# A change to a kernel

A Trainium2 kernel in raw Bass. Each change is traced through the code before it is run; then its result is given, and at the end why.

## The inputs

The reference program's inputs, by name, type and shape:

~~~text
x: float32 [32, 64, 1024]
cond_512: float32 [32, 128]
L0_cond_weights: float32 [4, 64, 64, 3]
L0_cond_biases: float32 [4, 64]
L0_cond_mod_w: float32 [4, 64, 128]
L0_cond_mod_b: float32 [4, 64]
L0_ffn_A: float32 [8, 16, 1024]
L0_ffn_B: float32 [8, 1024, 16]
L0_ffn_Wr: float32 [8, 1024]
L0_ffn_br: float32 [8]
L1_cond_weights: float32 [4, 64, 64, 3]
L1_cond_biases: float32 [4, 64]
L1_cond_mod_w: float32 [4, 64, 128]
L1_cond_mod_b: float32 [4, 64]
L1_ffn_gate: float32 [8, 16]
L1_ffn_kernel: float32 [1024, 1024]
L1_ffn_bias: float32 [1024]
L1_ffn_lora_A: float32 [16, 32, 1024]
L1_ffn_lora_B: float32 [16, 1024, 32]
L1_ffn_lora_A_shared: float32 [32, 1024]
L1_ffn_lora_B_shared: float32 [1024, 32]
L2_cond_weights: float32 [4, 64, 64, 3]
L2_cond_biases: float32 [4, 64]
L2_cond_mod_w: float32 [4, 64, 128]
L2_cond_mod_b: float32 [4, 64]
L2_ffn_base_W: float32 [1024, 1024]
L2_ffn_gate_W: float32 [28, 1024]
L2_ffn_lora_A: float32 [28, 8, 1024]
L2_ffn_lora_B: float32 [28, 1024, 8]
L3_cond_weights: float32 [4, 64, 64, 3]
L3_cond_biases: float32 [4, 64]
L3_cond_mod_w: float32 [4, 64, 128]
L3_cond_mod_b: float32 [4, 64]
L3_ffn_W: float32 [1024, 1024]
L3_ffn_b: float32 [1024]
L3_ffn_A: float32 [1024, 32]
L3_ffn_Bmat: float32 [32, 1024]
L3_ffn_LiMEs: float32 [8, 32]
~~~

## The kernel

This version passes the check below. Parts that the changes do not touch are left out, as marked.

~~~python
from contextlib import ExitStack
import concourse.bass as bass
from concourse import mybir
F32 = mybir.dt.float32
F32R = mybir.dt.float32r
U32 = mybir.dt.uint32
ACT = mybir.ActivationFunctionType
ALU = mybir.AluOpType
AX_X = mybir.AxisListType.X
RMAX = bass.bass_isa.ReduceOp.max
ds = bass.ds
LAYERS = 4
P = 128
B, C, L = 32, 64, 1024
M = L // 2
PAIRS = B // 2
GROUPS = PAIRS // 2
KB = L // P
STYLE = 128
TAPS = 3
CONV_SCALE = 1.0 / float((C * TAPS ** 2) ** 0.5)
DEMOD_EPS = 1e-8
S0, G1, G2, G3, DS, CB, BT1, BT2, BT3, BX = range(10)
NMOD = 10
WIN = 4
EDGE_OPS = 10
EDGE_GROUPS = ((0, 4), (4, 12), (16, 16))
EDGE_SETS = len(EDGE_GROUPS)
# ... lines 29 to 32 left out
PROJ_W = (136, 64, 252, 32)
Z_OPS = (5, 0, 16, 0)
def build(nc, a, out):
    ctx = ExitStack()
    with ctx:
        def sb(name, shape, dt=F32, stack=ctx):
            return stack.enter_context(nc.sbuf_tensor(name, shape, dt))
        def sem(name):
            return ctx.enter_context(nc.semaphore(name))
        def f(t):
            return t.bitcast(F32)
# ... lines 44 to 77 left out
        with ExitStack() as area:
# ... lines 79 to 81 left out
            newton = sb("newton", [P, 4, B], stack=area)
# ... lines 83 to 96 left out
        ident = sb("ident", [P, P])
# ... lines 98 to 108 left out
        bias_col = sb("bias_col", [P, 4])
# ... lines 110 to 119 left out
        s_all = sb("s_all", [P, 4, B])
        s_sq = sb("s_sq", [P, 4, B])
        d_all = sb("d_all", [P, 4, B])
        bias_v = sb("bias_v", [P, 2, B])
        mods = sb("mods", [P, NMOD, B])
        up_bias = sb("up_bias", [P, B, 12])
        mods_pair = sb("mods_pair", [P, 2, NMOD, 2])
# ... lines 127 to 141 left out
        with ExitStack() as area:
            proj_0 = sb("proj_0", [P, KB, PROJ_W[0]], stack=area)
            y_f = sb("y_f", [P, KB, P], stack=area)
# ... lines 145 to 154 left out
        tail_hi = sb("tail_hi", [P, 2, L], F32R)
        tail_lo = sb("tail_lo", [P, 2, L], F32R)
        proj_raw = sb("proj_raw", [P, KB, C])
        tail_raw = sb("tail_raw", [C + 1, L])
        z_sb = sb("z_sb", [P, 256])
        z_small = sb("z_small", [P, 160])
# ... lines 161 to 163 left out
        router_b = sb("router_b", [P, 8])
# ... lines 165 to 176 left out
        ps = ctx.enter_context(nc.psum_tensor("ps", [P, 8, 512], F32))
# ... lines 178 to 199 left out
        def smp(l, k, q):
            return 2 * (PAIRS * l + k) + q + 1
        def edge_count(l, g, step):
            return EDGE_OPS * (EDGE_SETS * l + g) + step
# ... lines 204 to 229 left out
        def sp_load_x(sp, l, k):
# ... lines 231 to 240 left out
        def pool_load_edge(gp, l, g):
            first, count = EDGE_GROUPS[g]
            if g > 0:
                gp.wait_ge(s["mods_ready"], l + 1)
            if not (l == 0 and g == 0):
                gp.wait_ge(s["dve_e"], edge_count(l, g - 1, 2))
# ... lines 247 to 251 left out
            for q in range(2):
                gp.wait_ge(stored[q], 16 * (GROUPS * (l - 1) + (first + count) // 4 + 1))
# ... lines 254 to 259 left out
        def sp_shift_filter(sp, l, k, samples=(0, 1)):
            for q in samples:
                sp.wait_ge(s["dve_k"], smp(l, k, q))
                t = f(filt[q][:])
                sp.dma_start(t[0:C, 1:WIN, :, 1, :], t[C:P, 0:WIN - 1, :, 0, :]).then_inc(filt_shifted[q], 16)
                sp.dma_start(t[C:P, :, :, 1, :], t[0:C, :, :, 0, :]).then_inc(filt_shifted[q], 16)
        def load_residual(sp, l, i, j):
            sp.wait_ge(stored[j], 16 * (i + GROUPS * l + 1))
            sp.dma_start(x_res[:, j, :], (x_rows if l == 0 else xs_rows)[2 * i + j]).then_inc(res_loaded[j], 16)
        def store_x(sp, l, i, j):
            sp.wait_ge(s["dve_o"], pid(l, 2 * i + j) + 2)
            sp.dma_start(xs_rows[2 * i + j], (x_out if l == 0 else x_res)[:, j, :]).then_inc(stored[j], 16)
        def sp_step(sp, l, i, j, more, load_next):
# ... lines 273 to 284 left out
            if more and l > 0:
                sp_shift_filter(sp, l, n + 2)
            if l == 1 and j == 1 and more:
                load_mixed_b(sp, i + 1)
            store_x(sp, l, i, j)
# ... lines 290 to 295 stand in the diff
            sp_load_x(sp, l + 1, 1)
            sp_shift_filter(sp, l + 1, 0)
            store_x(sp, l, i, 1)
            sp_load_x(sp, l + 1, 2)
            sp_shift_filter(sp, l + 1, 1)
        def act_root(act, l):
            act.wait_ge(s["var_ready"], l + 1)
            nc.scalar.activation(std[:], var[:], ACT.Sqrt).then_inc(s["std_ready"], 1)
        def act_filter_in(act, l, k, par):
            act.wait_ge(s["dve_mp"], pid(l, k) + 1)
            if not (l == 0 and is_zero(k)):
                act.wait_ge(s["pe_b"], pid(l, k))
            for q in range(2):
                nc.scalar.activation(gu_hi[:, q], down_T[:], ACT.Copy,
                                     scale=mods_pair[:, par, G3, q:q + 1]).then_inc(s["act_g"], 1)
        def act_halves(act, l, k, par):
            act.wait_ge(s["pe_b"], pid(l, k) + 1)
            for q in range(2):
                nc.scalar.activation(fb_hi[:, q], halves_ps[:, q], ACT.Copy,
                                     scale=mods_pair[:, par, G2, q:q + 1]).then_inc(s["act_b"], 1)
        def act_split_x(act, l, k, par):
            act.wait_ge(s["x_loaded"], 32 * (pid(l, k) + 1))
            if not (l == 0 and is_zero(k)):
                act.wait_ge(s["pe_p"], smp(l, k - 1, 1))
            for q in range(2):
                nc.scalar.activation(x_hi[:, q, 1:M + 1], x_part(l, q), ACT.Copy,
                                     scale=mods_pair[:, par, S0, q:q + 1]).then_inc(s["act_x"], 1)
        def x_part(l, q):
            return x_in[:, q] if l > 0 else x_nat[:, q, 0:L - 1:2]
        def act_first(act, l, k, q, par):
            act.wait_ge(s["pe_p"], smp(l, k, q))
            nc.scalar.activation(xp_hi[:, q, 1:M + 1], ps[:, 3 + 2 * q, :], ACT.Identity,
                                 bias=mods_pair[:, par, BX, q:q + 1]).then_inc(s["act_p"], 1)
        def act_filter(act, l, k, par, samples=(0, 1)):
            act.wait_ge(s["pe_k"], pid(l, k) + 1)
            for q in samples:
                if not (l == 0 and is_zero(k)):
                    act.wait_ge(s["pe_y"], smp(l, k - 1, q))
                nc.scalar.activation(filt[q][:, :, 0, 0, :], filter_ps[:, q], ACT.Copy,
                                     scale=mods_pair[:, par, G1, q:q + 1]).then_inc(s["act_k"], 1)
        def act_y(act, l, k, q, par):
            act.wait_ge(s["pe_y"], smp(l, k, q))
            nc.scalar.activation(y_nat[q][:], ps[:, 6 + q, :], ACT.Identity, bias=mods_pair[:, par, CB, q:q + 1],
                                 scale=mods_pair[:, par, DS, q:q + 1]).then_inc(s["act_y"], 1)
        def act_split_y(act, l, k):
            for q in range(2):
                src = ps[:, 3 + 2 * q, :].rearrange("p (b c) -> p b c", c=C)
                act.wait_ge(s["pe_t"], smp(l, k, q))
                if l > 0:
                    nc.scalar.activation(y_hi[:, :, C * q:C * q + C], src, ACT.Copy).then_inc(s["act_t"], 1)
                if l == 0:
                    nc.scalar.activation(y_f[:, :, C * q:C * q + C], src, ACT.Copy).then_inc(s["act_f"], 1)
        def whole_y(n, q):
            return smp(0, n, q)
# ... lines 350 to 365 left out
        def act_step(act, l, i, j, more, one_more):
# ... lines 367 to 382 left out
            if l == 2:
                act_route(act, l, n)
            if more:
                for q in range(2):
                    act_first(act, l, n + 2, q, j)
                act_filter(act, l, n + 2, j)
# ... lines 389 to 417 stand in the diff
            act_split_x(act, m, 0, 0)
# ... lines 419 to 439 stand in the diff
        links = [0]
        def link(dve, ins):
            links[0] += 1
            ins.then_inc(s["chain"], 1)
            dve.wait_ge(s["chain"], links[0])
        def tap(t, i, k):
            return t[:, i, :].rearrange("p (c k) -> p c k", k=TAPS)[:, :, k]
        def dve_prep_sq(dve, l):
            v = nc.vector
            dve.wait_ge(*cond_loaded(l))
            link(dve, v.tensor_tensor(wsq_tmp, w_nat[0:C], w_nat[0:C], ALU.mult))
            v.tensor_reduce(wsq_nat[:].rearrange("p i c -> p (i c)"),
                            wsq_tmp.rearrange("p i (c k) -> p (i c) k", k=TAPS), AX_X, ALU.add).then_inc(s["sq_forms"], 1)
        def dve_prep_forms(dve, l):
# ... lines 454 to 466 left out
        def dve_prep_blurred(dve, l):
# ... lines 468 to 511 left out
        def act_prep_modw(act, l):
            act.wait_ge(s["modw_T"], l + 1)
            copy_modw(act_copy, l).then_inc(s["modw_out"], 1)
        def act_prep_conv(act, l):
            if l == 0:
                act.wait_ge(s["cleared"], 1)
            act.wait_ge(s["forms_T"], l + 1)
            copy_conv(act_copy).then_inc(s["forms_hi"], 1)
        def dve_prep_lower(dve, l):
# ... lines 521 to 525 left out
            last.then_inc(s["forms_out"], 1)
        def dve_prep_s(dve, l):
            v = nc.vector
            dve.wait_ge(s["s_pe"], l + 1)
            for c in range(4):
                last = v.tensor_scalar(s_all[:, c], ps[:, 4, B * c:B * c + B], mod_b_col[:, c:c + 1], None, ALU.add)
            link(dve, last)
            v.tensor_tensor(s_sq[:], s_all[:], s_all[:], ALU.mult).then_inc(s["sq_ready"], 1)
        def dve_prep_var(dve, l):
            v = nc.vector
# ... lines 536 to 541 stand in the diff
            link(dve, v.reciprocal(d_all[:], std[:]))
            link(dve, v.tensor_tensor(newton[:], d_all[:], d_all[:], ALU.mult))
# ... lines 544 to 562 stand in the diff
            dve.wait_ge(s["bias_pe"], 2 * l + 1)
            link(dve, v.tensor_tensor(bias_v[:, 0], bias_cols[0], mods[:, G3], ALU.mult))
            v.tensor_tensor(bias_v[:, 0], bias_v[:, 0], mods[:, BT3], ALU.add).then_inc(s["bias_in"], 1)
        def dve_prep_bias_out(dve, l):
            v = nc.vector
# ... lines 568 to 579 stand in the diff
            nc.vector.tensor_copy(mods_pair[:, par], mods[:, :, ds(2 * k, 2)]).then_inc(s["dve_mp"], 1)
            dve.wait_ge(s["dve_mp"], pid(l, k) + 1)
        def dve_filter_in(dve, l, k, par):
            for q in range(2):
                dve.wait_ge(s["act_g"], smp(l, k, q))
                nc.vector.scalar_tensor_tensor(gu_lo[:, q], down_T[:], mods_pair[:, par, G3, q:q + 1], f(gu_hi[:, q]),
                                               ALU.mult, ALU.subtract).then_inc(s["dve_g"], 1)
        def dve_halves(dve, l, k, par):
            dve.wait_ge(s["act_b"], smp(l, k, 1))
            for q in range(2):
                nc.vector.scalar_tensor_tensor(fb_lo[:, q], halves_ps[:, q], mods_pair[:, par, G2, q:q + 1], f(fb_hi[:, q]),
                                               ALU.mult, ALU.subtract).then_inc(s["dve_b"], 1)
        def dve_split_x(dve, l, k, par, samples=(0, 1)):
            for q in samples:
                dve.wait_ge(s["act_x"], smp(l, k, q))
                nc.vector.scalar_tensor_tensor(x_lo[:, q, 1:M + 1], x_part(l, q), mods_pair[:, par, S0, q:q + 1],
                                               f(x_hi[:, q, 1:M + 1]), ALU.mult, ALU.subtract).then_inc(s["dve_x"], 1)
        def dve_first(dve, l, k, q, par):
            dve.wait_ge(s["act_p"], smp(l, k, q))
            nc.vector.scalar_tensor_tensor(xp_lo[:, q, 1:M + 1], ps[:, 3 + 2 * q, :], mods_pair[:, par, BX, q:q + 1],
                                           f(xp_hi[:, q, 1:M + 1]), ALU.add, ALU.subtract).then_inc(s["dve_l"], 1)
# ... lines 601 to 603 left out
            nc.vector.tensor_copy(xp_lo[0:C, q:q + 1, 1:M + 2:M], f(end_lo[:, b])).then_inc(s["dve_p"], 1)
        def dve_filter(dve, l, k, par, samples=(0, 1)):
            dve.wait_ge(s["act_k"], smp(l, k, samples[-1]))
            for q in samples:
                nc.vector.scalar_tensor_tensor(filt[q][:, :, 1, 0, :], filter_ps[:, q],
                                               mods_pair[:, par, G1, q:q + 1], f(filt[q][:, :, 0, 0, :]),
                                               ALU.mult, ALU.subtract).then_inc(s["dve_k"], 1)
        def dve_y(dve, l, g, k, q, par):
            dve.wait_ge(s["act_y"], smp(l, k, q))
            dve.wait_ge(s["dve_e"], edge_count(l, g, EDGE_OPS))
            ends = y_nat[q][:].rearrange("p (a b) -> p a b", b=2)[:, 0:M // 2:M // 2 - 1, :]
            nc.vector.tensor_copy(ends.unsqueeze(1), e_y[:, ds(2 * k + q, 1)]).then_inc(s["dve_y"], 1)
        def dve_edge(dve, l, g, stage_no):
# ... lines 617 to 620 left out
            def done(ins, step, wait=True):
                ins.then_inc(s["dve_e"], 1)
                if wait:
                    dve.wait_ge(s["dve_e"], edge_count(l, g, step))
# ... lines 625 to 640 left out
            bank, rows, src_w, dst, mul, add = {
# ... lines 642 to 662 left out
        def dve_y_lower(dve, l, n):
            for q in range(2):
                c = slice(C * q, C * q + C)
                dve.wait_ge(s["act_t"], smp(l - 1, n, q))
                src = ps[:, 3 + 2 * q, :].rearrange("p (b c) -> p b c", c=C)
                nc.vector.tensor_tensor(y_lo[:, :, c], src, f(y_hi[:, :, c]), ALU.subtract).then_inc(s["dve_t"], 1)
        def dve_add(dve, l, i, j):
# ... lines 670 to 704 left out
        def dve_step(dve, l, i, j, more, one_more, g_next=None, g_y=None):
# ... lines 706 to 735 left out
            if more:
                dve_first(dve, l, n + 2, 0, j)
                if edges:
                    dve_edge(dve, l, g_next, 3)
                dve_first(dve, l, n + 2, 1, j)
                dve_filter(dve, l, n + 2, j)
            if edges:
                dve_edge(dve, l, g_next, 4)
            dve_tail_in(dve, l, n)
# ... lines 745 to 789 stand in the diff
            dve_halves(dve, m, 0, 0)
            dve_edge(dve, m, 0, 2)
# ... lines 792 to 815 stand in the diff
        def mm3(out, st, mv, first, last, **kw):
            for t, (x0, x1) in enumerate(((0, 0), (1, 0), (0, 1))):
                ins = nc.tensor.matmul(out, st[x0], mv[x1], start=first and t == 0, stop=last and t == 2, **kw)
            return ins
        def pe_prep_modw(pe, l):
            tr = nc.tensor.transpose
# ... lines 822 to 833 left out
        def pe_prep_conv(pe, l):
            tr = nc.tensor.transpose
# ... lines 836 to 852 left out
        def pe_prep_norms(pe, l):
            pe.wait_ge(s["sq_ready"], l + 1)
            for c in range(4):
                last = nc.tensor.matmul(ps[:, 4, B * (4 + c):B * (5 + c)], wsq_T[:, c].rearrange("p h c -> p (h c)"), s_sq[0:C, c],
                                        start=True, stop=True)
            last.then_inc(s["d_pe"], 1)
        def pe_prep_bias(pe, l, step):
            mm = nc.tensor.matmul
# ... lines 861 to 872 left out
        def pe_edge(pe, l, g, stage_no):
            mm = nc.tensor.matmul
# ... lines 875 to 882 left out
            else:
                bank, rows, st, src, width = {
# ... lines 885 to 894 left out
        def pe_halves(pe, l, k):
            pe.wait_ge(s["dve_g"], smp(l, k, 1))
            for t in range(2):
                last = mm3(halves_ps[:, :, t:t + TAPS, :], [m[:, t].rearrange("p h c -> p (h c)") for m in (mid_hi, mid_lo)],
                           [g[:] for g in (gu_hi, gu_lo)], t == 0, True, skip_group_check=True)
            last.then_inc(s["pe_b"], 1)
        def pe_first(pe, l, k, q):
            pe.wait_ge(s["dve_x"], smp(l, k, q))
            for w in range(2):
                last = mm3(ps[:, 3 + 2 * q, :], [t[:, w] for t in (first_hi, first_lo)],
                           [x[:, q, w:w + M] for x in (x_hi, x_lo)], w == 0, w == 1)
            last.then_inc(s["pe_p"], 1)
        def pe_filter(pe, l, k):
            pe.wait_ge(s["dve_b"], smp(l, k, 1))
            for n, (b0, u0) in enumerate(((1, 0), (0, 0), (1, 1), (0, 1), (1, 2))):
                last = mm3(filter_ps[:, :, u0:u0 + 2, :], [t[:, n:n + 2].rearrange("p t c -> p (t c)") for t in (up_hi, up_lo)],
                           [t[:, :, b0:b0 + 3:2, :] for t in (fb_hi, fb_lo)], n == 0, True, skip_group_check=True)
            last.then_inc(s["pe_k"], 1)
# ... lines 913 to 920 left out
        def pe_transpose_y(pe, l, k, one_more, samples=(0, 1)):
# ... lines 922 to 960 left out
        def pe_step(pe, l, i, j, more, one_more, g_next=None):
# ... lines 962 to 983 left out
            if one_more:
                pe.wait_ge(s["act_y"], smp(l, n + 1, 1))
# ... lines 986 to 994 left out
            if edges:
                pe.wait_ge(s["dve_e"], edge_count(l, g_next, 6))
# ... lines 997 to 1002 left out
            if edges:
                pe.wait_ge(s["dve_e"], edge_count(l, g_next, EDGE_OPS))
            pe_tail(pe, l, i, j)
        def pe_enter(pe, m, between):
            pe.wait_ge(s["mods_ready"], m + 1)
            pe_edge(pe, m, 0, 1)
            pe.wait_ge(s["dve_e"], edge_count(m, 0, 4))
# ... lines 1010 to 1015 left out
            pe.wait_ge(s["dve_e"], edge_count(m, 0, 6))
            pe_filter(pe, m, 0)
            pe_edge(pe, m, 0, 4)
        def pe_drain_0(pe):
            l, m, i, n = 0, 1, GROUPS - 1, PAIRS - 2
            pe_transpose_y(pe, l, n, True)
            pe_conv(pe, l, n + 1, 0)
            pe_prep_modw(pe, m)
            pe.wait_ge(s["act_f"], whole_y(n, 1))
            pe.wait_ge(s["dve_o"], pid(l, n) + 1)
# ... lines 1026 to 1044 stand in the diff
                return
            m, i, n = l + 1, GROUPS - 1, PAIRS - 2
            pe_transpose_y(pe, l, n, True)
            pe_conv(pe, l, n + 1, 0)
            pe_prep_modw(pe, m)
# ... lines 1050 to 1052 left out
            pe.wait_ge(s["act_y"], smp(l, n + 1, 1))
# ... lines 1054 to 1061 left out
            pe.wait_ge(s["forms_out"], m + 1)
            pe_transpose_y(pe, l, n + 1, False)
            pe_prep_bias(pe, m, 0)
            pe_prep_bias(pe, m, 1)
            pe.wait_ge(s["dve_t"], smp(l - 1, n + 1, 1))
            pe_project(pe, l, i, 1)
            pe.wait_ge(s["dve_o"], pid(l, n + 1) + 1)
            pe_ffn(pe, l, n + 1, 0)
            pe_enter(pe, m, lambda: pe_project_T(pe, l, i, 1))
            pe_ffn(pe, l, n + 1, 1)
# ... lines 1072 to 1077 stand in the diff
            pe.wait_ge(s["dve_e"], edge_count(m, 0, EDGE_OPS))
            pe_conv(pe, m, 0, 1)
# ... lines 1080 to 1086 stand in the diff
        def kb_cols(t, kb):
            return t[:, (kb // 2) * 2 * P + kb % 2:(kb // 2 + 1) * 2 * P:2]
        def natural(t):
            return t.rearrange("p (h m) -> p m h", h=2)
        def raw_count(l, t):
            return 16 * (2 * (l - 2) + t // 4 + 1)
        def ffn_load(act, l):
# ... lines 1094 to 1107 left out
            if l == 2:
                act.wait_ge(s["narrow_pe"], 2)
                for q in range(2):
                    act.wait_ge(stored[q], 16 * (GROUPS + 1))
# ... lines 1112 to 1131 left out
        shared_a = nat_b[0:32].rearrange("p o c -> p (o c)")[:, 768:768 + L]
# ... lines 1133 to 1165 left out
        def narrow_parts(l):
# ... lines 1167 to 1179 left out
            if l in (0, 2):
                for blk, rows in ((0, P),) if l == 0 else ((0, P), (1, 96)):
                    for half in range(2):
                        hi, lo = (natural(t[0:rows, blk])[:, 256 * half:256 * half + 256] for t in (tail_hi, tail_lo))
                        bank = (7, 5)[half] if l == 0 else WIDE_BANKS[2 * blk + half]
                        parts.append((hi, lo, ps[0:rows, bank, :].rearrange("p (m h) -> p m h", h=2)))
            return parts[4:] + parts[:4] if l == 2 else parts
        WIDE_BANKS = (3, 5, 0, 1)
# ... lines 1188 to 1210 left out
        def pe_narrow_0(pe):
            tr = nc.tensor.transpose
# ... lines 1213 to 1220 left out
        def pe_narrow(pe, l, half):
            if l != 2:
                return
            tr = nc.tensor.transpose
# ... lines 1225 to 1227 left out
            for r in range(4 * half, 4 * half + 4):
                bank = WIDE_BANKS[r % 4]
# ... lines 1230 to 1238 left out
                else:
                    blk, rows = ((0, P), (1, 96))[r // 2]
# ... lines 1241 to 1290 left out
        def act_turn_w(act, g, ob, j):
            act.wait_ge(s["wide_pe"], turned(3, g))
            nc.scalar.activation(kernel_half(w_hi, ob, j), w_turned, ACT.Copy).then_inc(s["raw_act"], 1)
        def dve_turn_w(dve, g, ob, j):
            dve.wait_ge(s["raw_act"], part_count(3, g))
            nc.vector.tensor_tensor(kernel_half(w_lo, ob, j), w_turned, f(kernel_half(w_hi, ob, j)),
                                    ALU.subtract).then_inc(s["raw_dve"], 1)
# ... lines 1298 to 1317 left out
                return
            for n in range(WIDE_PARTS[l]):
                dve_part(dve, l, NARROW_PARTS[l] + n, wide_part(l, n))
        def pe_shared(pe):
# ... lines 1322 to 1357 stand in the diff
                              allow_slow_non_contiguous=True).then_inc(s["gate_loaded"], 16)
        def load_adapters(sp):
            sp.dma_start(mix_in[0][:], w(1, "ffn_lora_A").rearrange("n (c r) d -> c n (r d)", c=8)).then_inc(mix_loaded[0], 16)
            sp.dma_start(mix_in[1][:], w(1, "ffn_lora_B").rearrange("n (c o) r -> c n (o r)", c=8)).then_inc(mix_loaded[1], 16)
        def gate_prep(dve):
            v = nc.vector
            link(dve, v.tensor_reduce(gate_own[:], ident[:].rearrange("p (c n) -> p c n", c=8), AX_X, ALU.add))
            dve.wait_ge(s["gate_loaded"], 8 * 16)
            v.tensor_tensor(gate_mat[:], gate_rep[:].unsqueeze(1).to_broadcast([P, 8, GROUPS]),
                            gate_own[:].unsqueeze(2).to_broadcast([P, 8, GROUPS]), ALU.mult).then_inc(s["gate_ready"], 1)
# ... lines 1368 to 1379 left out
        def mix_act(act, t):
# ... lines 1381 to 1386 left out
            nc.scalar.activation(dst, src, ACT.Copy).then_inc(s["mix_act"], 1)
# ... lines 1388 to 1394 left out
        def load_mixed_a(sp, g):
# ... lines 1396 to 1399 left out
            sp.dma_start(proj_raw[:, :, 0:32], mixed_a_dram[g].rearrange("p (k r) -> p k r", r=32)).then_inc(s["adapt_loaded"], 16)
        def load_mixed_b(sp, g):
# ... lines 1402 to 1405 left out
            sp.dma_start(tail_raw[0:32, :], mixed_b_dram[g]).then_inc(s["mixed_loaded"], 16)
        def split_adapter_act(act, g):
            act.wait_ge(s["adapt_loaded"], 16 * g + 16)
            act.wait_ge(s["pe_zt"], pid(1, 2 * g))
            nc.scalar.activation(proj_hi[:, :, 0:32], proj_raw[:, :, 0:32], ACT.Copy).then_inc(s["adapt_act"], 1)
        def split_adapter_dve(dve, g):
            dve.wait_ge(s["adapt_act"], g + 1)
            nc.vector.tensor_tensor(proj_hi[:, :, C:C + 32], proj_raw[:, :, 0:32], f(proj_hi[:, :, 0:32]),
                                    ALU.subtract).then_inc(s["adapt_dve"], 1)
# ... lines 1415 to 1424 left out
        def split_mixed_dve(dve, g):
            dve.wait_ge(s["mixed_act"], g + 1)
            for h in range(2):
                last = nc.vector.tensor_tensor(mixed_rows(tail_lo, h, False), mixed_rows(tail_raw, h, True),
                                               f(mixed_rows(tail_hi, h, False)), ALU.subtract)
            last.then_inc(s["mixed_dve"], 1)
# ... lines 1431 to 1433 left out
        def act_route(act, l, n):
            if l == 0:
                act.wait_ge(s["dve_z"], zc(l, n, 2))
                nc.scalar.activation(z_small[:, 16:24], z_small[:, 0:8], ACT.Exp, bias=z_small[:, 8:9],
                                     accum_out=z_small[:, 9:10]).then_inc(s["act_z"], 1)
            if l == 2:
                act.wait_ge(s["dve_z"], zc(l, n, 3))
                nc.scalar.activation(z_small[:, 41:42], z_small[:, 40:41], ACT.Exp).then_inc(s["act_z"], 1)
        def act_tail_in(act, l, n):
            act.wait_ge(s["pe_zt"], pid(l, n) + 1)
            if l == 3:
                act.wait_ge(s["dve_zt"], pid(l, n))
                nc.scalar.activation(z_sb[0:32, 0:P], ps[32:C, 0, 0:P], ACT.Copy)
                nc.scalar.activation(h_part[:, ds(P * n, P)], ps[C:C + 16, 0, 0:P], ACT.Copy).then_inc(s["act_zt"], 1)
                return
# ... lines 1449 to 1455 stand in the diff
                dve.wait_ge(s["dve_z"], zc(l, n, step))
            if l in (1, 3):
# ... lines 1458 to 1470 stand in the diff
                diff, e2, den, p1, p2, apart = (z_small[:, c:c + 1] for c in range(40, 46))
                above, equal, seen, keep = (z_small[:, c:c + 28] for c in (48, 76, 104, 132))
                v.tensor_copy(lg, ps[:, 6, 224:252]).then_inc(s["dve_z"], 1)
                done(v.max(z_small[:, 32:40], ps[:, 6, 224:252]), 2)
                done(v.tensor_tensor(diff, second, first, ALU.subtract), 3)
                done(v.tensor_scalar(above, lg, second, None, ALU.is_gt), 4)
                done(v.tensor_scalar(equal, lg, second, None, ALU.is_equal), 5)
# ... lines 1478 to 1481 left out
                dve.wait_ge(s["act_z"], PAIRS + n + 1)
# ... lines 1483 to 1491 left out
        def dve_tail_in(dve, l, n):
            v = nc.vector
            dve.wait_ge(s["act_zt"], pid(l, n) + 1)
            if l == 3:
                for c in range(3):
                    last = v.tensor_tensor(zt_nat[32 * c:32 * c + 32, ds(P * n, P)], ps[0:32, 0, 0:P], z_sb[0:32, 0:P], ALU.add)
                last.then_inc(s["dve_zt"], 1)
                return
# ... lines 1500 to 1510 stand in the diff
                    pe.wait_ge(s["adapt_dve"], i + 1)
                for kb in range(KB):
                    last = mm3(ps[0:C, 6, 0:P], [proj_hi[:, kb, 0:C], proj_hi[:, kb, C:2 * C]],
                               [t[:, kb] for t in (y_hi, y_lo)], kb == 0, kb == KB - 1)
                last.then_inc(s["pe_zt"], 1)
            if l == 2:
                for kb in range(KB):
# ... lines 1518 to 1526 left out
        def pe_project_T(pe, l, i, j):
# ... lines 1528 to 1534 left out
        def pe_tail(pe, l, i, j):
# ... lines 1536 to 1539 left out
            for h in range(2):
                cols = slice(M * h, M * h + M)
                rows = (P,) if l == 0 else (65,) if l == 1 else (P, 96)
# ... lines 1543 to 1705 left out
        def final_dve(dve):
# ... lines 1707 to 1761 left out
            def add(p):
# ... lines 1763 to 1797 left out
        def final_pe(pe):
            mm = nc.tensor.matmul
# ... lines 1800 to 2021 left out
            dve.sem_inc(s["kernel_dve"], 1)
# ... lines 2023 to 2125 left out
~~~

## The check

Each version is built for the chip and then run in the instruction-level simulator with its race detector on. The run must end, and the outputs must be finite and agree with the reference within bounds. A version can fail by a data race, a semaphore race, a deadlock, NaN or inf, wrong values, a read of memory that it has not written, or a refusal by the build. The simulator fills memory that was never written with NaN and refuses most reads of bytes that still belong to an earlier tile.

## Change 1, to the kernel above

~~~diff
--- before.py
+++ after.py
@@ -290,6 +290,16 @@
         def sp_drain(sp, l):
             i = GROUPS - 1
             load_residual(sp, l, i, 0)
+            if l == 0:
+                load_residual(sp, l, i, 1)
+                sp_load_x(sp, 1, 0)
+                store_x(sp, l, i, 0)
+                sp_load_x(sp, 1, 1)
+                store_x(sp, l, i, 1)
+                sp_shift_filter(sp, 1, 0)
+                sp_load_x(sp, 1, 2)
+                sp_shift_filter(sp, 1, 1)
+                return
             store_x(sp, l, i, 0)
             load_residual(sp, l, i, 1)
             sp_load_x(sp, l + 1, 0)
@@ -389,29 +399,44 @@
             act_tail_in(act, l, n)
             if l == 1 and j == 1:
                 split_adapter_act(act, i + 1)
+        def act_drain_0(act):
+            l, m, n = 0, 1, PAIRS - 2
+            act_split_y(act, l, n)
+            act_prep_modw(act, m)
+            for q in range(2):
+                act_y(act, l, n + 1, q, 1)
+            act_route(act, l, n)
+            act_split_y(act, l, n + 1)
+            act_root(act, m)
+            act_tail_in(act, l, n)
+            act_prep_conv(act, m)
+            act_filter_in(act, m, 0, 0)
+            act_route(act, l, n + 1)
+            act_split_x(act, m, 0, 0)
+            act_tail_in(act, l, n + 1)
+            act_halves(act, m, 0, 0)
+            act_filter_in(act, m, 1, 1)
+            act_first(act, m, 0, 0, 0)
+            act_filter(act, m, 0, 0)
+            act_first(act, m, 0, 1, 0)
+            act_split_x(act, m, 1, 1)
         def act_drain(act, l):
+            if l == 0:
+                act_drain_0(act)
+                return
             m, n = l + 1, PAIRS - 2
             act_split_y(act, l, n)
             act_prep_modw(act, m)
-            act_y(act, l, n + 1, 0, 1)
-            if l == 0:
-                act_route(act, l, n)
-            act_y(act, l, n + 1, 1, 1)
+            for q in range(2):
+                act_y(act, l, n + 1, q, 1)
             if l == 1:
                 split_mixed_act(act, GROUPS - 1)
             if l == 2:
                 act_route(act, l, n)
-            if l == 0:
-                act_tail_in(act, l, n)
             act_root(act, m)
-            if l > 0:
-                act_prep_conv(act, m)
-                act_tail_in(act, l, n)
+            act_prep_conv(act, m)
+            act_tail_in(act, l, n)
             act_split_y(act, l, n + 1)
-            if l == 0:
-                act_route(act, l, n + 1)
-                act_prep_conv(act, m)
-                act_tail_in(act, l, n + 1)
             act_filter_in(act, m, 0, 0)
             if l == 2:
                 act_route(act, l, n + 1)
@@ -419,21 +444,23 @@
             act_halves(act, m, 0, 0)
             act_first(act, m, 0, 0, 0)
             act_first(act, m, 0, 1, 0)
-            if l > 0:
-                act_tail_in(act, l, n + 1)
+            act_tail_in(act, l, n + 1)
             act_filter(act, m, 0, 0)
             act_filter_in(act, m, 1, 1)
             act_split_x(act, m, 1, 1)
         def act_fill(act, m):
             act_halves(act, m, 1, 1)
             act.wait_ge(s["pe_o"], pid(m, 0))
+            if m == 1:
+                act_shared_a(act)
+                act_shared_b(act, 0)
             act_narrow(act, m, 0)
             act_y(act, m, 0, 0, 0)
+            if m == 1:
+                act_shared_b(act, 1)
             act_narrow(act, m, 1)
             act_y(act, m, 0, 1, 0)
             act_filter(act, m, 1, 1)
-            if m == 1:
-                act_shared(act)
             act_wide(act, m)
             for q in range(2):
                 act_first(act, m, 1, q, 1)
@@ -536,6 +563,15 @@
             dve.wait_ge(s["d_pe"], l + 1)
             v.tensor_scalar(var[:], ps[:, 4, 4 * B:8 * B].rearrange("p (c b) -> p c b", b=B), CONV_SCALE ** 2, DEMOD_EPS,
                             ALU.mult, ALU.add).then_inc(s["var_ready"], 1)
+        def dve_prep_mods_s(dve, l):
+            v = nc.vector
+            v.tensor_copy(mods[:, S0], s_all[:, 0])
+            v.tensor_scalar(mods[:, BT3], s_all[:, 3], bias_col[:, 2:3], None, ALU.mult)
+            link(dve, v.tensor_scalar(mods[:, BT2], s_all[:, 2], bias_col[:, 1:2], 2.0, ALU.mult, ALU.mult))
+            v.tensor_copy(bias_v[:, 1], mods[:, BT2]).then_inc(s["bias_in"], 1)
+            link(dve, v.tensor_copy(up_bias[:], mods[:, BT2].unsqueeze(2).to_broadcast([P, B, 12])))
+            v.tensor_scalar(up_bias[0:C, :, 0:1], up_bias[0:C, :, 0:1], 7.0 / 8.0, None, ALU.mult)
+            link(dve, v.tensor_scalar(up_bias[C:P, :, 11:12], up_bias[C:P, :, 11:12], 7.0 / 8.0, None, ALU.mult))
         def dve_prep_mods(dve, l):
             v = nc.vector
             dve.wait_ge(s["std_ready"], l + 1)
@@ -544,19 +580,12 @@
             link(dve, v.tensor_tensor(newton[:], newton[:], var[:], ALU.mult))
             link(dve, v.tensor_scalar(newton[:], newton[:], -0.5, 1.5, ALU.mult, ALU.add))
             link(dve, v.tensor_tensor(d_all[:], d_all[:], newton[:], ALU.mult))
-            v.tensor_copy(mods[:, S0], s_all[:, 0])
             for m, x0, x1 in ((G1, d_all[:, 0], d_all[:, 1]), (G2, s_all[:, 1], s_all[:, 2]), (G3, d_all[:, 2], s_all[:, 3])):
                 v.scalar_tensor_tensor(mods[:, m], x0, CONV_SCALE, x1, ALU.mult, ALU.mult)
             v.tensor_scalar(mods[:, DS], d_all[:, 3], CONV_SCALE, None, ALU.mult)
             v.tensor_scalar(mods[:, BT1], d_all[:, 1], bias_col[:, 0:1], None, ALU.mult)
-            v.tensor_scalar(mods[:, BT2], s_all[:, 2], bias_col[:, 1:2], 2.0, ALU.mult, ALU.mult)
-            link(dve, v.tensor_scalar(mods[:, BT3], s_all[:, 3], bias_col[:, 2:3], None, ALU.mult))
-            link(dve, v.tensor_copy(up_bias[:], mods[:, BT2].unsqueeze(2).to_broadcast([P, B, 12])))
-            v.tensor_scalar(up_bias[0:C, :, 0:1], up_bias[0:C, :, 0:1], 7.0 / 8.0, None, ALU.mult)
-            link(dve, v.tensor_scalar(up_bias[C:P, :, 11:12], up_bias[C:P, :, 11:12], 7.0 / 8.0, None, ALU.mult))
             link(dve, v.tensor_tensor(newton[:, 0], var[:, 0], d_all[:, 0], ALU.mult))
-            v.tensor_scalar(mods[:, BX], newton[:, 0], bias_col[:, 0:1], 1.0 / CONV_SCALE, ALU.mult, ALU.mult)
-            v.tensor_copy(bias_v[:, 1], mods[:, BT2]).then_inc(s["bias_in"], 1)
+            link(dve, v.tensor_scalar(mods[:, BX], newton[:, 0], bias_col[:, 0:1], 1.0 / CONV_SCALE, ALU.mult, ALU.mult))
         bias_cols = [ps[:, 4, (9 + n) * B:(10 + n) * B] for n in range(2)]
         def dve_prep_bias(dve, l):
             v = nc.vector
@@ -568,12 +597,14 @@
             dve.wait_ge(s["bias_pe"], 2 * l + 2)
             link(dve, v.tensor_tensor(mods[:, CB], bias_cols[1], mods[:, DS], ALU.mult))
             link(dve, v.tensor_scalar(mods[:, CB], mods[:, CB], bias_col[:, 3:4], None, ALU.add))
+        def dve_prep_pads(dve, l):
+            v = nc.vector
             for t, pad in ((e_x, 17), (e_h, 15), (e_z, 13), (e_z2, 11)):
                 v.memset(t[:, :, 0:pad + 1:pad], 0.0)
             v.memset(f(x_hi[:, :, 0:1]), 0.0)
             v.memset(f(x_lo[:, :, 0:1]), 0.0).then_inc(s["mods_ready"], 1)
-        DVE_PREP = (dve_prep_sq, dve_prep_forms, dve_prep_blurred, dve_prep_s, dve_prep_var, dve_prep_mods,
-                    dve_prep_lower, dve_prep_bias, dve_prep_bias_out)
+        DVE_PREP = (dve_prep_sq, dve_prep_forms, dve_prep_blurred, dve_prep_s, dve_prep_var, dve_prep_mods_s, dve_prep_mods,
+                    dve_prep_lower, dve_prep_bias, dve_prep_bias_out, dve_prep_pads)
         def dve_mods_pair(dve, l, k, par):
             if l > 0 or not isinstance(k, int):
                 dve.wait_ge(s["act_y"], smp(l, k - 2, 1))
@@ -745,45 +776,71 @@
             if l == 1 and j == 1:
                 split_adapter_dve(dve, i + 1)
             dve_add(dve, l, i, j)
+        def dve_drain_0(dve):
+            l, m, i, n, g = 0, 1, GROUPS - 1, PAIRS - 2, EDGE_SETS - 1
+            dve_prep_sq(dve, m)
+            dve_prep_forms(dve, m)
+            dve_y(dve, l, g, n + 1, 0, 1)
+            dve_prep_blurred(dve, m)
+            dve_y(dve, l, g, n + 1, 1, 1)
+            dve_prep_s(dve, m)
+            dve_route(dve, l, n)
+            dve_prep_var(dve, m)
+            dve_prep_mods_s(dve, m)
+            dve_prep_mods(dve, m)
+            dve_tail_in(dve, l, n)
+            dve_prep_lower(dve, m)
+            dve_prep_pads(dve, m)
+            dve_mods_pair(dve, m, 0, 0)
+            dve_edge(dve, m, 0, 0)
+            dve_filter_in(dve, m, 0, 0)
+            dve_route(dve, l, n + 1, 7)
+            dve_prep_bias(dve, m)
+            dve_edge(dve, m, 0, 1)
+            dve_add(dve, l, i, 0)
+            dve_tail_in(dve, l, n + 1)
+            dve_split_x(dve, m, 0, 0)
+            dve_prep_bias_out(dve, m)
+            nc.vector.tensor_copy(mods_pair[:, 0, CB], mods[:, CB, 0:2])
+            dve_halves(dve, m, 0, 0)
+            dve_edge(dve, m, 0, 2)
+            dve_mods_pair(dve, m, 1, 1)
+            dve_filter_in(dve, m, 1, 1)
+            dve_first(dve, m, 0, 0, 0)
+            dve_add(dve, l, i, 1)
+            dve_filter(dve, m, 0, 0)
+            dve_edge(dve, m, 0, 3)
+            dve_first(dve, m, 0, 1, 0)
+            dve_edge(dve, m, 0, 4)
+            dve_split_x(dve, m, 1, 1)
         def dve_drain(dve, l):
+            if l == 0:
+                dve_drain_0(dve)
+                return
             m, i, n, g = l + 1, GROUPS - 1, PAIRS - 2, EDGE_SETS - 1
             dve_prep_sq(dve, m)
-            if l > 0:
-                dve_y_lower(dve, l, n)
+            dve_y_lower(dve, l, n)
             dve_prep_forms(dve, m)
             dve_y(dve, l, g, n + 1, 0, 1)
-            if l == 0:
-                dve_route(dve, l, n)
             dve_prep_s(dve, m)
             dve_y(dve, l, g, n + 1, 1, 1)
-            if l > 0:
-                if l == 1:
-                    split_mixed_dve(dve, i)
-                dve_route(dve, l, n)
-                dve_prep_var(dve, m)
-            else:
-                dve_tail_in(dve, l, n)
-                dve_prep_var(dve, m)
-                dve_add(dve, l, i, 0)
+            if l == 1:
+                split_mixed_dve(dve, i)
+            dve_route(dve, l, n)
+            dve_prep_var(dve, m)
             dve_prep_blurred(dve, m)
+            dve_prep_mods_s(dve, m)
             dve_prep_mods(dve, m)
-            if l > 0:
-                dve_tail_in(dve, l, n)
-                dve_prep_lower(dve, m)
-                dve_add(dve, l, i, 0)
-                dve_prep_bias(dve, m)
-                dve_y_lower(dve, l, n + 1)
-            else:
-                dve_route(dve, l, n + 1)
-                dve_prep_lower(dve, m)
-                dve_tail_in(dve, l, n + 1)
-                dve_prep_bias(dve, m)
-                dve_add(dve, l, i, 1)
+            dve_tail_in(dve, l, n)
+            dve_prep_lower(dve, m)
+            dve_add(dve, l, i, 0)
+            dve_prep_bias(dve, m)
+            dve_y_lower(dve, l, n + 1)
             dve_prep_bias_out(dve, m)
+            dve_prep_pads(dve, m)
             dve_mods_pair(dve, m, 0, 0)
             dve_edge(dve, m, 0, 0)
-            if l > 0:
-                dve_route(dve, l, n + 1)
+            dve_route(dve, l, n + 1)
             dve_filter_in(dve, m, 0, 0)
             dve_edge(dve, m, 0, 1)
             dve_split_x(dve, m, 0, 0)
@@ -792,24 +849,25 @@
             dve_first(dve, m, 0, 0, 0)
             dve_edge(dve, m, 0, 3)
             dve_first(dve, m, 0, 1, 0)
-            if l > 0:
-                dve_tail_in(dve, l, n + 1)
+            dve_tail_in(dve, l, n + 1)
             dve_filter(dve, m, 0, 0)
             dve_edge(dve, m, 0, 4)
             dve_mods_pair(dve, m, 1, 1)
             dve_filter_in(dve, m, 1, 1)
-            if l > 0:
-                dve_add(dve, l, i, 1)
+            dve_add(dve, l, i, 1)
             dve_split_x(dve, m, 1, 1)
         def dve_fill(dve, m):
             dve_halves(dve, m, 1, 1)
+            if m == 1:
+                dve_shared_a(dve)
+                dve_shared_b(dve, 0)
             dve_narrow(dve, m, 0)
             dve_y(dve, m, 0, 0, 0, 0)
+            if m == 1:
+                dve_shared_b(dve, 1)
             dve_narrow(dve, m, 1)
             dve_y(dve, m, 0, 0, 1, 0)
             dve_filter(dve, m, 1, 1)
-            if m == 1:
-                dve_shared(dve)
             dve_wide(dve, m)
             for q in range(2):
                 dve_first(dve, m, 1, q, 1)
@@ -1026,19 +1084,30 @@
             pe_project(pe, l, i, 0)
             pe_conv(pe, l, n + 1, 1)
             pe_prep_s(pe, m)
+            pe_transpose_y(pe, l, n + 1, False)
+            pe_prep_norms(pe, m)
             pe_project_T(pe, l, i, 0)
-            pe_prep_norms(pe, m)
+            pe.wait_ge(s["act_f"], whole_y(n + 1, 1))
+            pe_prep_conv(pe, m)
+            pe_project(pe, l, i, 1, 7)
             pe_tail(pe, l, i, 0)
-            pe_transpose_y(pe, l, n + 1, False)
-            pe.wait_ge(s["act_f"], whole_y(n + 1, 1))
+            pe_prep_bias(pe, m, 0)
+            pe.wait_ge(s["mods_ready"], m + 1)
+            pe_edge(pe, m, 0, 1)
+            pe_project_T(pe, l, i, 1)
+            pe_prep_bias(pe, m, 1)
+            pe.wait_ge(s["dve_e"], edge_count(m, 0, 4))
+            pe_halves(pe, m, 0)
+            pe_edge(pe, m, 0, 2)
+            pe.wait_ge(s["forms_out"], m + 1)
+            pe_first(pe, m, 0, 0)
             pe.wait_ge(s["dve_o"], pid(l, n + 1) + 1)
-            pe_project(pe, l, i, 1)
-            pe_prep_conv(pe, m)
-            pe_project_T(pe, l, i, 1)
-            pe_prep_bias(pe, m, 0)
             pe_tail(pe, l, i, 1)
-            pe_prep_bias(pe, m, 1)
-            pe_enter(pe, m, lambda: None)
+            pe.wait_ge(s["dve_e"], edge_count(m, 0, 6))
+            pe_filter(pe, m, 0)
+            pe_edge(pe, m, 0, 3)
+            pe_first(pe, m, 0, 1)
+            pe_edge(pe, m, 0, 4)
         def pe_drain(pe, l):
             if l == 0:
                 pe_drain_0(pe)
@@ -1072,6 +1141,8 @@
             pe_tail(pe, l, i, 1)
         def pe_fill(pe, m):
             pe_halves(pe, m, 1)
+            if m == 1:
+                pe_shared(pe)
             pe_narrow(pe, m, 0)
             pe_conv(pe, m, 0, 0)
             pe_narrow(pe, m, 1)
@@ -1080,7 +1151,8 @@
             pe.wait_ge(s["dve_k"], smp(m, 0, 1))
             pe_filter(pe, m, 1)
             if m == 1:
-                pe_shared(pe)
+                pe.wait_ge(s["shared_ready"], 1)
+                pe.wait_ge(s["kernel_dve"], 2 * GROUPS + 1)
             pe_wide(pe, m)
             pe_first(pe, m, 1, 0)
             pe_first(pe, m, 1, 1)
@@ -1322,36 +1394,40 @@
             tr = nc.tensor.transpose
             pe.wait_ge(s["small_loaded"], small_count(1))
             pe.wait_ge(s["dve_o"], pid(1, 0) + 1)
+            pe.wait_ge(s["dve_p"], smp(1, 0, 0))
             for kb in range(KB):
-                tr(ps[:, 5, 32 * kb:32 * kb + 32], kb_cols(shared_a, kb), ident[0:32, 0:32])
+                tr(ps[:, 3, 32 * kb:32 * kb + 32], kb_cols(shared_a, kb), ident[0:32, 0:32])
             for ob in range(8):
                 last = tr(ps[0:C, ob // 4, P * (ob % 4):P * (ob % 4) + P], shared_b[:, ob], ident[:])
             last.then_inc(s["narrow_pe"], 1)
-            pe.wait_ge(s["shared_ready"], 1)
-            pe.wait_ge(s["kernel_dve"], 2 * GROUPS + 1)
-        def dve_shared(dve):
+        def dve_shared_a(dve):
             v = nc.vector
             v.memset(f(zt_hi[C:C + 1, 0]), 1.0)
             v.memset(f(zt_lo[C:C + 1, 0]), 0.0)
             dve.wait_ge(s["narrow_pe"], 2)
-            v.tensor_copy(proj_raw[:, :, 32:64], ps[:, 5, 0:256].rearrange("p (k r) -> p k r", r=32))
+            v.tensor_copy(proj_raw[:, :, 32:64], ps[:, 3, 0:256].rearrange("p (k r) -> p k r", r=32))
             for half in range(2):
                 last = v.tensor_copy(tail_raw[32:64, 512 * half:512 * half + 512], ps[32:64, half, :])
             last.then_inc(s["shared_ready"], 1)
             dve.wait_ge(s["adapt_act"], 1)
             v.tensor_tensor(proj_hi[:, :, C:2 * C], proj_raw[:], f(proj_hi[:, :, 0:C]), ALU.subtract).then_inc(s["adapt_dve"], 1)
-            dve.wait_ge(s["base_act"], 1)
-            for rows in (slice(32, C), slice(C, C + 1)):
-                v.tensor_tensor(natural(tail_lo[rows, 0]), tail_raw[rows, :].rearrange("p (m h) -> p m h", h=2),
-                                f(natural(tail_hi[rows, 0])), ALU.subtract)
-        def act_shared(act):
+        shared_rows = (slice(32, C), slice(C, C + 1))
+        def halves_of(t, rows):
+            return t[rows, :].rearrange("p (m h) -> p h m", h=2)
+        def turned_half(t, rows):
+            return t[rows, 0].rearrange("p (h m) -> p h m", h=2)
+        def dve_shared_b(dve, part):
+            rows = shared_rows[part]
+            dve.wait_ge(s["base_act"], part + 1)
+            nc.vector.tensor_tensor(turned_half(tail_lo, rows), halves_of(tail_raw, rows), f(turned_half(tail_hi, rows)), ALU.subtract)
+        def act_shared_a(act):
             act.wait_ge(s["small_loaded"], small_count(1))
             act.wait_ge(s["shared_ready"], 1)
             act.wait_ge(s["adapt_loaded"], 16)
             nc.scalar.activation(proj_hi[:, :, 0:C], proj_raw[:], ACT.Copy).then_inc(s["adapt_act"], 1)
-            for rows in (slice(32, C), slice(C, C + 1)):
-                last = nc.scalar.activation(natural(tail_hi[rows, 0]), tail_raw[rows, :].rearrange("p (m h) -> p m h", h=2), ACT.Copy)
-            last.then_inc(s["base_act"], 1)
+        def act_shared_b(act, part):
+            rows = shared_rows[part]
+            nc.scalar.activation(turned_half(tail_hi, rows), halves_of(tail_raw, rows), ACT.Copy).then_inc(s["base_act"], 1)
         def load_gates(act):
             for c in range(8):
                 act.dma_start(gate_rep[16 * c:16 * c + 16], w(1, "ffn_gate").rearrange("b n -> n b"),
@@ -1449,7 +1525,7 @@
             for b, rows in enumerate(ZT_ROWS[l]):
                 last = nc.scalar.activation(zt_hi[0:rows, b, :], ps[0:rows, 6, P * b:P * b + P], ACT.Copy)
             last.then_inc(s["act_zt"], 1)
-        def dve_route(dve, l, n):
+        def dve_route(dve, l, n, bank=0):
             v = nc.vector
             def done(ins, step):
                 ins.then_inc(s["dve_z"], 1)
@@ -1458,13 +1534,13 @@
                 return
             dve.wait_ge(s["pe_z"], pid(l // 2, n) + 1)
             if l == 0:
-                done(v.tensor_tensor(z_small[:, 0:8], ps[:, 0, P:P + 8], router_b[:], ALU.add), 1)
+                done(v.tensor_tensor(z_small[:, 0:8], ps[:, bank, P:P + 8], router_b[:], ALU.add), 1)
                 done(v.tensor_reduce(z_small[:, 8:9], z_small[:, 0:8], AX_X, ALU.max, negate=True), 2)
                 dve.wait_ge(s["act_z"], n + 1)
                 done(v.reciprocal(z_small[:, 10:11], z_small[:, 9:10]), 3)
                 done(v.tensor_scalar(z_small[:, 11:12], z_small[:, 10:11], 16.0, None, ALU.mult), 4)
                 done(v.scalar_tensor_tensor(z_sb[:, 0:P].rearrange("p (h r) -> p h r", h=8),
-                                            ps[:, 0, 0:P].rearrange("p (h r) -> p h r", h=8), z_small[:, 11:12],
+                                            ps[:, bank, 0:P].rearrange("p (h r) -> p h r", h=8), z_small[:, 11:12],
                                             z_small[:, 16:24].unsqueeze(2).to_broadcast([P, 8, 16]), ALU.mult, ALU.mult), 5)
             if l == 2:
                 lg, first, second = z_small[:, 0:28], z_small[:, 32:33], z_small[:, 33:34]
@@ -1500,11 +1576,11 @@
             for b, rows in enumerate(ZT_ROWS[l]):
                 last = v.tensor_tensor(zt_lo[0:rows, b, :], ps[0:rows, 6, P * b:P * b + P], f(zt_hi[0:rows, b, :]), ALU.subtract)
             last.then_inc(s["dve_zt"], 1)
-        def pe_project(pe, l, i, j):
+        def pe_project(pe, l, i, j, bank=0):
             mm = nc.tensor.matmul
             if l == 0:
                 for kb in range(KB):
-                    last = mm(ps[:, 0, 0:PROJ_W[l]], y_f[:, kb], proj_0[:, kb], start=kb == 0, stop=kb == KB - 1)
+                    last = mm(ps[:, bank, 0:PROJ_W[l]], y_f[:, kb], proj_0[:, kb], start=kb == 0, stop=kb == KB - 1)
                 last.then_inc(s["pe_z"], 1)
             if l == 1:
                 if j == 0:
~~~

### Trace

1. Hunks in order.
 - `sp_drain`: a layer-0 order of residual loads, x loads, stores and filter shifts.
 - `act_drain_0`, and `act_drain` for l>0.
 - `act_fill`: the shared parts move to the front.
 - `dve_prep_mods_s` split out of `dve_prep_mods`; `dve_prep_pads` split out of `dve_prep_bias_out`, taking `mods_ready` with it.
 - `dve_drain_0`, `dve_drain`, `dve_fill`.
 - `pe_drain_0` inlines `pe_enter`.
 - `pe_fill` moves `pe_shared`.
 - `pe_shared` uses bank 3 instead of 5; `base_act` is now counted 1, 2.
 - `bank` argument (7) for `pe_project` and `dve_route`.

2. SP. Does the new order hang? `store_x(0, 7, 0)` needs `dve_o` at 14+2=16, from `dve_add(i, 0)`. `sp_load_x(1, 1)` follows; its waits are left out, but a wait for the split of pair (1,0) would be met before `dve_add(i, 1)`. `store_x` for pair 15 needs 17, and the shift of (1,0) needs `dve_k`, which follows `dve_add(i, 1)` on DVE. The printed lines show no cycle here.

3. Moved mods. `bias_v[:, 1]` reads BT2 after the `link` on BT2. BT3 and S0 stand before that link on the same engine. `up_bias` ends in a link, and BX is now linked. `pe_prep_bias` step 0 finds `bias_in` raised earlier, with its data written. Each producer keeps its wait.

4. CB. `dve_mods_pair(dve, m, 0, 0)` runs before CB is recomputed and copies the old value. `nc.vector.tensor_copy(mods_pair[:, 0, CB], mods[:, CB, 0:2])` follows the linked CB. It has no increment, but `dve_halves` and `dve_filter` come later on DVE, and the convolution whose result `act_y(1, 0, q)` reads depends on `dve_k`. Pair 1 copies mods after CB. Values are right.

5. Bank 7. `pe_project(pe, l, i, 1, 7)` follows `act_f >= whole_y(n + 1, 1)`. On ACT both `act_y(n+1)` precede `act_split_y(n+1)`, so bank 7 is free. `dve_route(dve, l, n + 1, 7)` reads it, and the step `pe_project_T(i, 1)` consumes its result well before `pe_conv(m, 0, 1)`. `y_f` is rewritten only after `pe_t` for pair 15, which PE issues behind `pe_project(i, 0)`; the Trainium skill's tensor-engine page states that matmuls complete in program order.

6. Drain cycle by hand. PE `prep_norms` needs `sq_ready` 2, from `dve_prep_s`, ahead of `dve_route(n)`. `project_T(i,0)` needs route n, whose Exp is in `act_route(n)` before `act_split_y(n+1)`. `act_root` needs `var_ready`, after route n. `tail(i,0)` follows `prep_conv`, so ACT can raise `forms_hi` and DVE can pass `dve_prep_lower`. `project_T(i,1)` needs route 15, after `dve_filter_in(0)`. `pe_first(m,0,0)` needs `dve_split_x`, after `tail_in(n+1)`, whose ACT half follows `split_x`. `tail(i,1)` needs `dve_o` 16, already reached. The printed waits all have earlier producers.

7. Shared parts. `pe_shared` writes bank 3: `dve_p >= smp(1,0,0)` = 33 follows `dve_first`, which followed ACT's read. Banks 0 and 1: `dve_o >= 17` covers the last `dve_add`. Reuse is guarded by `shared_ready` before `pe_wide`. `tail_hi` is overwritten after `pe_o >= 16`. Part 0 waits `base_act` 1, part 1 waits 2; each ACT call increments once. `p (m h) -> p h m` against `p (h m) -> p h m` keeps the old mapping. `act_shared_a` now needs `adapt_loaded` earlier; where group 0's load is issued is left out, so this stays open.

8. Bank 4. `bias_cols` are `ps[:, 4, 288:320]` and `ps[:, 4, 320:352]`. Formerly `mods_ready` was raised after `dve_prep_bias_out` had read them, and `pe_enter` started with that wait. Now `dve_prep_pads` raises it before `dve_prep_bias` and `dve_prep_bias_out`. What may PE write between? PE issues `pe_edge(1)`, `project_T`, `prep_bias(1)`, waits `dve_e` step 4, then `pe_halves`, `pe_edge(2)`, and only then `forms_out` and `pe_first`.

9. What holds PE until `dve_prep_bias_out` has read `bias_cols[1]`? DVE order is edge 1, `dve_add(i,0)`, `tail_in(n+1)`, `split_x`, `dve_prep_bias_out`. The wait `edge_count(m, 0, 4)` is met at the end of edge 1. `pe_halves` waits only `dve_g`, which came earlier still. No printed wait orders `pe_halves` or `pe_edge(2)` behind the read.

10. Which banks do these use? The definitions of `halves_ps` and `filter_ps`, and the edge dictionaries, are left out. Bounds follow from printed lines: first uses 3 and 5, y uses 6 and 7, and the `dve_o` waits before bank 0 and before `pe_shared` on 0 and 1 point to the tail there. Four windows of 64 for two samples are 512 fp32, one full bank each. The remaining banks are 2 and 4, so one of halves and filter seems to lie in bank 4. The wait at step 4 before `pe_halves` and at step 6 before `pe_filter` looks like a release of a bank that edge 1 and edge 2 share with them.

11. Both placements tested. With halves in bank 4, `pe_halves` writes it while DVE may be reading `bias_cols[1]`. With filter there, `pe_filter` itself is safe, since `dve_b` comes after `dve_prep_bias_out`, but edge 2 in the same bank is not. If instead halves and filter share bank 2, `dve_filter_in(m,1)` now precedes `dve_filter(m,0)`, so `dve_g` alone would not hold `pe_halves(m,1)` until `filter_ps` of pair 0 is read. Only a placement of edge 2 outside filter's bank, with halves in 2, closes all three. The Trainium skill's PSUM page says that a TensorE write beside a VectorE read of one bank and quadrant is a collision, whatever the columns.

12. Weighing. Values, `base_act` counts and bank 7 close. The order lost with `mods_ready` is the largest exposure: PE edge and halves writes against the late reads of bank 4. The bank map is inferred, so this is a likelihood. The forecast is a data race in the layer-0 drain; an early wait on `adapt_loaded` is a lesser risk of a hang.

Verdict before the run: it fails with a data race (chance of passing: 45 in 100).

### Result

The version failed with a data race.

~~~text
PsumBankConflict: PSUM bank conflict (core 0): DVE READ(ps) and the earlier PE WRITE(ps) both use PSUM bank 4, partitions 0-31, and nothing orders them: the earlier instruction is PE instruction #1500 and engine DVE is only synchronized with PE instructions through #1491.
Prior Instruction I-7909 :  PE Matmult out=[dt.float32@ps_set+2048:[[4096, 128], [1, 48]]] in=[dt.float32@e_h_set+2:[[256, 64], [8, 8], [1, 6]], dt.float32@up_st_set+256:[[384, 64], [1, 128]]] start_tensor_calc=False stop_tensor_calc=True tile_size=(64, 128) tile_position=(0, 0)  update:S[pe_e]++1
Current Instruction I-3148 : DVE TensorTensor wait:S[bias_pe]>=4 out=[dt.float32@mods_set+160:[[320, 128], [1, 32]]] in=[dt.float32@ps_set+2368:[[4096, 128], [1, 32]], dt.float32@mods_set+128:[[320, 128], [1, 32]]] op=AluOpType.mult  update:S[chain]++1
~~~

## Trying a fix

Steps 9 and 11 found it: the DVE read at ps+2368, waiting `bias_pe` 4, is `bias_cols[1]`; PE #1500, reading `e_h`, is likely edge 2 in bank 4. Early `mods_ready` lost the order. `dve_b` follows the read, so PE must wait for it.

~~~diff
--- before.py
+++ after.py
@@ -1099,4 +1099,5 @@
             pe.wait_ge(s["dve_e"], edge_count(m, 0, 4))
             pe_halves(pe, m, 0)
+            pe.wait_ge(s["dve_b"], smp(m, 0, 1))
             pe_edge(pe, m, 0, 2)
             pe.wait_ge(s["forms_out"], m + 1)
~~~

`dve_halves(dve, m, 0, 0)` raises `dve_b` to 34 after `dve_prep_bias_out` and needs only `pe_halves` from PE, so edge 2 is ordered behind the read without a cycle. Halves likely sit outside bank 4, since edge 2 followed them without a printed wait. The remaining risks are that this placement is wrong, or that another lost order or the earlier shared parts were hidden behind the first fault. Chance of passing: 68 in 100.

The patched version passed the check.

The run confirms that the wait orders edge 2 behind the CB read; the patched version was not run on a chip. It cures the fault and keeps the early `mods_ready`, giving up edge 2's overlap with `dve_halves`. "needs only `pe_halves` from PE" is false: `dve_prep_bias_out` first waits `bias_pe` 4, from `pe_prep_bias(pe, m, 1)`. That stands earlier on PE, so no cycle arises. That halves lie outside bank 4 was a guess at left-out lines.

## Why change 1 failed

Before the change `mods_ready` rose at the end of `dve_prep_bias_out`, and `pe_enter` opened on that wait, so no edge matmul of layer m could run beside the CB read.

The Trainium skill's PSUM page gives the rule: TensorE writing beside a VectorE read in one bank and quadrant collides even at disjoint columns. A chip whose timing overlaps them would raise the error (not run).

The trace in hindsight. The forecast was right. Steps 8 and 9 decided it: the early `mods_ready` and no printed wait holding edge 2 behind the CB read. Step 10 inferred from printed lines, with the definitions left out, that one of halves and filter seems to lie in bank 4, and step 11 rested on it; the message settles that an edge matmul writes bank 4, by its place on PE most likely edge 2's. Of the alternatives in step 11, halves in bank 4 is likely excluded, since the patched version still issues `pe_halves` with no wait behind the CB read; the worry over `pe_halves(m, 1)` also meets unchanged lines there, so it did not fail the check. The early wait on `adapt_loaded` in step 7 stands in the patched version too, and that run ended.

To carry over. When a ready-semaphore is raised earlier by splitting a preparation function, list every read and write that the old increment stood behind, and find for each a wait, or a chain of waits, that still orders it against the other engines' next conflicting access. In this kernel's SBUF tensors that is an access to the same bytes of which one is a write; in PSUM it is any access by another engine to the same bank and quadrant.
